# A change to a kernel

A Trainium2 kernel in raw Bass. Each change is traced through the code before it is run; then its result is given, and at the end why.

## The inputs

The reference program's inputs, by name, type and shape:

~~~text
L0_attn_x: float32 [4, 1024, 128]
L0_attn_Wq: float32 [128, 128]
L0_attn_bq: float32 [128]
L0_attn_Wk: float32 [128, 128]
L0_attn_bk: float32 [128]
L0_attn_Wv: float32 [128, 128]
L0_attn_bv: float32 [128]
L0_attn_Wo: float32 [128, 128]
L0_attn_bo: float32 [128]
L0_attn_rel_emb: float32 [32, 16]
L0_ffn_q_node_w: float32 [15, 128]
L0_ffn_q_node_b: float32 [15]
L0_ffn_q_w1: float32 [16, 128, 64]
L0_ffn_q_b1: float32 [16, 64]
L0_ffn_q_w2: float32 [16, 64, 128]
L0_ffn_q_b2: float32 [16, 128]
L0_ffn_k_node_w: float32 [15, 128]
L0_ffn_k_node_b: float32 [15]
L0_ffn_k_w1: float32 [16, 128, 64]
L0_ffn_k_b1: float32 [16, 64]
L0_ffn_k_w2: float32 [16, 64, 128]
L0_ffn_k_b2: float32 [16, 128]
L0_ffn_v_node_w: float32 [15, 128]
L0_ffn_v_node_b: float32 [15]
L0_ffn_v_w1: float32 [16, 128, 64]
L0_ffn_v_b1: float32 [16, 64]
L0_ffn_v_w2: float32 [16, 64, 128]
L0_ffn_v_b2: float32 [16, 128]
L1_attn_Wq: float32 [128, 128]
L1_attn_Wk: float32 [128, 128]
L1_attn_Wv: float32 [128, 128]
L1_ffn_W_r: float32 [128, 128]
L1_ffn_W_k: float32 [128, 128]
L1_ffn_W_v: float32 [128, 128]
L1_ffn_mu_r: float32 [128]
L1_ffn_mu_k: float32 [128]
~~~

## The kernel

This version passes the check below. Parts that the changes do not touch are left out, as marked.

~~~python
from contextlib import ExitStack
import concourse.bass as bass
from concourse import mybir
ALU = mybir.AluOpType
ACT = mybir.ActivationFunctionType
AXX = mybir.AxisListType.X
F32, F32R = mybir.dt.float32, mybir.dt.float32r
BF16 = mybir.dt.bfloat16
P = 128
B = 4
T = 1024
D = 128
HEADS = 16
HD = D // HEADS
NT = B * T // P
TPB = T // P
CH = 512
TPC = CH // P
CPB = T // CH
NCH = B * T // CH
EPS = 1e-5
# ... lines 22 to 40 left out
PAIRS = 6
# ... lines 42 to 48 left out
class Mem:
    def __init__(self, nc, ctx, tag):
        self.nc, self.ctx, self.tag = nc, ctx, tag
    def sb(self, name, shape, dt=F32):
        return self.ctx.enter_context(self.nc.sbuf_tensor(f"{self.tag}_{name}", shape, dt))
    def ps(self, name, shape, dt=F32):
        return self.ctx.enter_context(self.nc.psum_tensor(f"{self.tag}_{name}", shape, dt))
# ... lines 56 to 107 stand in the diff
        for t in range(TPC):
            last = pe.transpose(out[:, t * P:(t + 1) * P], self.xn[:, c % 2, t, :], identf[:, :])
        last.then_inc(self.xn_turned, 1)
def project_heads(nc, m, g, w, ins=None):
    first = ins is not None
    norm = Norm(m, g["x"])
# ... lines 114 to 117 left out
    psT = [m.ps(f"psT{u}", [P, CH]) for u in range(2)]
    psQK = [m.ps(f"psQK{u}", [P, 2, CH]) for u in range(2)]
    psV = [m.ps(f"psV{u}", [P, CH]) for u in range(2)]
# ... lines 121 to 124 left out
    if first:
        squares = ["L0_attn_Wq", "L0_attn_Wk", "L0_attn_Wv", "L0_attn_Wo", "L1_ffn_W_r", "L1_ffn_W_k", "L1_ffn_W_v"]
        wnat = m.sb("wnat", [P, 7, D])
        nodes_nat = m.sb("nodes_nat", [FF * NODES, D])
# ... lines 129 to 144 left out
    with nc.Block() as block:
        @block.sync
        def _(sp):
            def load_x(c):
                src = bass.AP(ins["L0_attn_x"].tensor, c * CH * D, [[D, P], [P * D, TPC], [1, D]])
                sp.dma_start(g["x"][:, c * TPC:(c + 1) * TPC, :], src).then_inc(x_loaded[c], 16)
            def opening():
# ... lines 152 to 154 left out
                for i in range(4):
                    sp.dma_start(wnat[:, i, :], ins[squares[i]]).then_inc(heads_loaded, 16)
                load_x(1)
                for i in range(4, 7):
                    sp.dma_start(wnat[:, i, :], ins[squares[i]]).then_inc(rest_loaded, 16)
# ... lines 160 to 167 left out
                for half in (0, HALF):
                    sp.dma_start(g["masks"][HALF - half:P - half, 1, :, :], g["masks"][half:half + HALF, 0, :, :]).then_inc(masks_swapped, 16)
# ... lines 170 to 175 left out
            def store(c, part, ready):
                sp.wait_ge(ready, 2 * c + 2)
                u = c % BUFS
                at = c // CPB * (PAIRS * P * T) + c % CPB * CH
# ... lines 180 to 199 left out
        def _(dve):
# ... lines 201 to 216 left out
            def values(c):
# ... lines 218 to 220 left out
                if first:
                    bv = g["bv"][:, :]
                    bv = bass.AP(bv.tensor, bv.offset, [list(bv.ap[0]), [0, TPC], [HD, HEADS], [1, HD]])
                    dve.tensor_tensor(v_all, vin, bv, ALU.add).then_inc(v_taken, 1)
# ... lines 225 to 233 left out
            for k in range(NCH + 2):
                if k < NCH:
                    norm.refine(dve, k)
                if k == 0 and first:
                    dve.wait_ge(heads_turned, 1)
                    dve.tensor_copy(g["w_a"][:, :, :], psQK[1][:, 0, :].rearrange("p (i d) -> p i d", d=D)).then_inc(heads_copied, 1)
# ... lines 240 to 245 left out
        def _(pool):
            if first:
                pool.memset(g["identf"][:, :], 0.0).then_inc(made, 1)
# ... lines 249 to 260 left out
            def bias(c):
                if c == 0:
                    pool.wait_ge(bo_loaded, 16)
                pool.wait_ge(norm.xn_ready, c + 1)
                xs = g["x"][:, c * TPC:(c + 1) * TPC, :]
                pool.tensor_tensor(xs, xs, g["bo"][:, :].unsqueeze(1).to_broadcast([P, TPC, D]), ALU.add).then_inc(x_biased, 1)
# ... lines 267 to 274 left out
        def _(act):
            def turned(c):
                act.wait_ge(norm.xn_turned, c + 1)
                if c >= 2:
                    act.wait_ge(v_done, c - 1)
                act.activation(xnT[:, c % 2, :], psT[c % 2][:, :], ACT.Copy).then_inc(xnT_ready, 1)
            def high(c, i):
# ... lines 282 to 285 left out
                if first:
                    act.activation(out, src, ACT.Identity, bias=g["bias_qk"][:, i:i + 1]).then_inc(hi_ready, 1)
                else:
                    act.activation(out, src, ACT.Copy, scale=HEAD_SCALE if i == 0 else 1.0).then_inc(hi_ready, 1)
            def middle(c, i):
                act.wait_ge(rest_ready, 2 * c + i + 1)
                act.activation(parts[c % BUFS][:, i, 1, :], rest[:, c % 2, i, :], ACT.Copy).then_inc(mid_ready, 1)
            if first:
# ... lines 294 to 298 left out
                act.activation(erow[:, :], psV[1][0:HEADS, 0:ERW], ACT.Exp, scale=HEAD_SCALE).then_inc(erow_ready, 1)
            norm.take_root(act, 0)
            for k in range(NCH + 2):
# ... lines 302 to 309 left out
                if k == 0 and first:
                    act.wait_ge(rest_turned, 1)
                    act.activation(g["w_d"][:, :, :], psQK[1][:, 1, 0:3 * D].rearrange("p (i d) -> p i d", d=D), ACT.Copy).then_inc(rest_copied, 1)
                    act.activation(g["node_wT"][:, 0:FF * NODES], psQK[1][:, 1, 3 * D:3 * D + FF * NODES], ACT.Copy).then_inc(rest_copied, 1)
# ... lines 314 to 321 left out
        def _(pe):
            def turn(c):
                if c >= 2:
                    pe.wait_ge(xnT_ready, c - 1)
                norm.turn(pe, c, psT[c % 2], g["identf"])
            def project(c):
                pe.wait_ge(xnT_ready, c + 1)
                if c == 0 and first:
                    pe.wait_ge(heads_copied, 1)
                if c == 1 and first:
                    pe.wait_ge(rest_copied, 2)
                    pe.wait_ge(erow_ready, 1)
                for i in range(2):
                    if c >= 2:
                        pe.wait_ge(rest_ready, 2 * (c - 2) + i + 1)
                    pe.matmul(psQK[c % 2][:, i, :], w[:, i, :], xnT[:, c % 2, :], start=True, stop=True).then_inc(qk_done, 1)
                if c >= 2:
                    pe.wait_ge(v_taken, c - 1)
                for t in range(TPC):
                    last = pe.matmul(psV[c % 2][:, t * D:(t + 1) * D], xnT[:, c % 2, t * P:(t + 1) * P], w[:, 2, :], start=True, stop=True)
                last.then_inc(v_done, 1)
# ... lines 343 to 351 left out
            if first:
# ... lines 353 to 355 left out
                pe.transpose(psQK[1][:, 1, 3 * D:3 * D + FF * NODES], nodes_nat[:, :], g["identf"][0:FF * NODES, 0:FF * NODES]).then_inc(rest_turned, 1)
# ... lines 357 to 360 left out
class Ring:
    def __init__(self, order, heads, banks):
        self.order, self.heads, self.banks = order, heads, banks
# ... lines 364 to 373 left out
def load_parts(sp, tile, src, n, done):
    at = (n % B) * PAIRS * P * T + (n // B) * HD * T
    for r in (0, HALF):
        sp.dma_start(tile[r:r + PROWS, :], bass.AP(src.tensor, at, [[P * T, PAIRS], [T, HD], [1, T]])).then_inc(done, 16)
# ... lines 378 to 382 left out
def attend_causal(nc, m, g):
# ... lines 384 to 397 left out
    def place(kb, qb):
        for unit, pieces in enumerate(PIECES):
            at = unit * CH
# ... lines 401 to 428 left out
    with nc.Block() as block:
# ... lines 430 to 460 left out
        def _(dve):
            for u in range(BUFS):
                dve.memset(kS[u][:, :], 1.0).then_inc(cleared, 1)
            for n in range(NG):
                p = n % 2
                for i, blocks in enumerate(MAXIMA):
                    dve.wait_ge(maxima_done, n * NM + i + 1)
                    at = 0
# ... lines 469 to 481 left out
                dve.tensor_scalar(nm[:, p, 0, :], mx[:, p, :], -1.0, None, ALU.mult).then_inc(nm_hi, 1)
                dve.wait_ge(nm_hi, n + 1)
                dve.scalar_tensor_tensor(nm[:, p, 1, :], mx[:, p, :], -1.0, nm[:, p, 0, :], ALU.mult, ALU.subtract).then_inc(nm_ready, 1)
        @block.gpsimd
        def _(pool):
# ... lines 487 to 498 left out
            for n in range(NG):
                pr = probs[n % 2]
                for kb, unit in zip(NEAR_ORDER, NEAR_AFTER):
# ... lines 502 to 504 left out
                    pool.tensor_tensor(pr[:, a:a + w], pr[:, a:a + w], bass.AP(eb.tensor, eb.offset + NEAR - 1, [list(eb.ap[0]), [-1, w]]),
                                       ALU.mult).then_inc(near_done, 1)
# ... lines 507 to 509 left out
        def _(act):
            def take_rows(n):
# ... lines 512 to 514 left out
                act.activation(mrow[n % 2][:, :], ring.bank(ring.rows(n))[0:SHIFTS * TPB, 0:P], ACT.Copy).then_inc(slot_taken, 1)
            def take_o(n):
# ... lines 517 to 519 left out
                act.activation(oT[n % 2][:, :], psO[:, 0:2 * P], ACT.Copy).then_inc(o_taken, 1)
# ... lines 521 to 537 left out
        def _(pe):
# ... lines 539 to 542 left out
            def maxima(n, i):
# ... lines 544 to 550 left out
                ps = psM[k % 2]
                at = 0
# ... lines 553 to 573 left out
            def scores(n, unit):
# ... lines 575 to 579 left out
                ps, r = ring.bank(i), ring.row(i)
                at = 0
# ... lines 582 to 638 left out
def attend_full(nc, m, g):
# ... lines 640 to 666 left out
    with nc.Block() as block:
# ... lines 668 to 708 left out
        def _(pool):
# ... lines 710 to 732 left out
            for n in range(NG):
# ... lines 734 to 736 left out
                for kb in range(TPB):
                    pool.wait_ge(slot_taken, ring.index(n, (kb, kb * P // CH)) + 1)
                    pool.tensor_tensor(masked[n % 2][:, kb, :], probs[n % 2][:, kb, kb * P:(kb + 1) * P], g["tri"][:, 0:P],
                                       ALU.mult).then_inc(near_done, 1)
        @block.scalar
        def _(act):
            def take_rows(n):
# ... lines 744 to 746 left out
                act.activation(mrow[n % 2][:, :], ring.bank(ring.rows(n))[0:SHIFTS * TPB, 0:P], ACT.Copy).then_inc(slot_taken, 1)
            def take_o(n):
# ... lines 749 to 751 left out
                act.activation(oT[n % 2][:, :], psO[:, 0:2 * P], ACT.Copy).then_inc(o_taken, 1)
# ... lines 753 to 770 left out
        def _(pe):
# ... lines 772 to 802 left out
            def values(n, kb):
# ... lines 804 to 825 left out
                if kb in (3, 7):
                    half = kb // 4
# ... lines 828 to 876 left out
class Gather:
    def __init__(self, nc, m, g):
        self.g = g
        self.den, self.rden = m.sb("den", [P, B, P]), m.sb("rden", [P, B, P])
        self.num = [m.sb(f"num{i}", [P, T]) for i in range(2)]
        self.inv = [m.sb(f"inv{i}", [P, T]) for i in range(2)]
        self.den_loaded = [m.sem(f"den_loaded{b}") for b in range(B)]
        self.rden_stored = [m.sem(f"rden_stored{b}") for b in range(B)]
        self.loaded = [m.sem(f"heads_loaded{b}") for b in range(B)]
        self.rden_ready, self.att_ready = m.sem("rden_ready"), m.sem("att_ready")
# ... lines 887 to 889 left out
    def divide(self, pool, c, att):
        b = c // CPB
        if c % CPB == 0:
            pool.wait_ge(self.loaded[b], 32)
        num, inv = (t[b % 2][:, :] for t in (self.num, self.inv))
        at, step = (0, 2 * P) if c % CPB == 0 else ((TPC - 1) * 2 * P + P, -2 * P)
        num, inv = (bass.AP(t.tensor, t.offset + at, [list(t.ap[0]), [step, TPC], [1, P]]) for t in (num, inv))
        pool.tensor_tensor(att.rearrange("p (t w) -> p t w", w=P), num, inv, ALU.mult).then_inc(self.att_ready, 1)
# ... lines 898 to 916 left out
    def load_num(self, sp, b):
        o = self.g["o_dram"].tensor
        sp.dma_start(self.num[b % 2][:, :], bass.AP(o, b * (VW * T), [[B * VW * T, HEADS], [T, HD], [1, T]])).then_inc(self.loaded[b], 16)
    def load_inv(self, sp, b):
        sp.wait_ge(self.rden_stored[b], 16)
# ... lines 922 to 929 stand in the diff
    limit = m.sb("limit", [P, NN])
    bits = m.sb("bits", [P, 2, TPC, NN, 2], BF16)
    way = [m.sb(f"way{d}", [P, TPC * TREES, 2 ** (d + 1)], BF16) for d in range(1, DEPTH - 1)]
    sel = m.sb("sel", [P, 2, TPC, SELROW], BF16)
    b2f, b2d = m.sb("b2f", [P, FF, D]), m.sb("b2d", [P, FF, D])
    b2s = m.sb("b2s", [P, PARTS, FF, D], BF16)
    psY = [m.ps(f"psY{u}", [P, TPC, D]) for u in range(2)]
    psT = [m.ps(f"psT{u}", [P, CH]) for u in range(2)]
    psN = [m.ps(f"psN{u}", [P, TPC, NN]) for u in range(2)]
    psL = [m.ps(f"psL{u}", [P, CH], BF16) for u in range(2)]
    projected, added, limit_ready = m.sem("projected"), m.sem("added"), m.sem("limit_ready")
# ... lines 941 to 949 left out
    with nc.Block() as block:
        @block.sync
        def _(sp):
# ... lines 953 to 959 left out
            gather.load(sp)
# ... lines 961 to 965 left out
            gather.load_rest(sp, 2)
            load_weights(1)
            gather.load_rest(sp, 3)
# ... lines 969 to 982 left out
        def _(pool):
            def divide(c):
                if c >= AHEAD:
                    pool.wait_ge(projected, c - AHEAD + 1)
                gather.divide(pool, c, att[:, c % AHEAD, :])
# ... lines 988 to 997 left out
            def split_second_bias():
# ... lines 999 to 1007 left out
                for i, (rows, at, part) in enumerate(((slice(0, SELROW), 0, 0), (slice(SELROW, P), 0, 1), (slice(SELROW, P), 1, 2))):
                    pool.wait_ge(b2p_done, i + 1)
                    pool.tensor_copy(g["b2p"][rows, at, :, :], b2s[rows, part, :, :]).then_inc(b2p_done, 1)
                pool.wait_ge(b2p_done, 4)
            pool.memset(b2f[:, :, :], 0.0).then_inc(b2_cleared, 1)
            for c in range(AHEAD):
                divide(c)
            for k in range(NCH):
                if k + AHEAD < NCH:
                    divide(k + AHEAD)
# ... lines 1018 to 1023 left out
        def _(dve):
            def add(c):
                xs = g["x"][:, c * TPC:(c + 1) * TPC, :]
                dve.wait_ge(projected, c + 1)
                dve.tensor_tensor(xs, psY[c % 2][:, :, :], xs, ALU.add).then_inc(added, 1)
                dve.wait_ge(added, c + 1)
                norm.statistics(dve, c)
            def route(c):
                u = c % 2
                dve.wait_ge(noded, c + 1)
                if c >= 2:
                    dve.wait_ge(sel_ready, c - 1)
                for side, op in ((1, ALU.is_ge), (0, ALU.is_lt)):
                    dve.tensor_tensor(bits[:, u, :, :, side], psN[u][:, :, :], limit[:, :].unsqueeze(1).to_broadcast([P, TPC, NN]), op).then_inc(bits_ready, 1)
                dve.wait_ge(bits_ready, 2 * c + 2)
                taken = bits[:, u, :, :, :]
                def turns(d):
                    return bass.AP(taken.tensor, taken.offset + 2 * (2 ** d - 1), [list(taken.ap[0]), [2 * NODES, TPC * TREES], [2, 2 ** d], [1, 2]])
                def reached(t, step, count):
                    return bass.AP(t.tensor, t.offset, [list(t.ap[0]), [step, TPC * TREES], [1, count], [0, 2]])
                def children(t):
                    return t.rearrange("p k (n s) -> p k n s", s=2)
                if c >= 1:
                    dve.wait_ge(way_ready[1], c)
                dve.tensor_tensor(children(way[0][:, :, :]), reached(taken, 2 * NODES, 2), turns(1), ALU.mult).then_inc(way_ready[0], 1)
                dve.wait_ge(way_ready[0], c + 1)
                if c >= 1:
                    dve.wait_ge(sel_ready, c)
                dve.tensor_tensor(children(way[1][:, :, :]), reached(way[0][:, :, :], 4, 4), turns(2), ALU.mult).then_inc(way_ready[1], 1)
                dve.wait_ge(way_ready[1], c + 1)
                if c >= 2:
                    dve.wait_ge(sel_turned, c - 1)
                leaf = sel[:, u, :, :].rearrange("p t (f n s) -> p (t f) n s", f=TREES, s=2)
                dve.tensor_tensor(leaf, reached(way[1][:, :, :], 8, 8), turns(3), ALU.mult).then_inc(sel_ready, 1)
            for b in range(B):
# ... lines 1059 to 1071 stand in the diff
                act.wait_ge(norm.xn_turned, c + 1)
                if c >= 2:
                    act.wait_ge(noded, c - 1)
                    act.wait_ge(low_done, c - 1)
                act.activation(xnT[:, c % 2, :], psT[c % 2][:, :], ACT.Copy).then_inc(xnT_ready, 1)
                act.activation(g["x_hi"][:, c * CH:(c + 1) * CH], psT[c % 2][:, :], ACT.Copy).then_inc(high_ready, 1)
            def selected(c):
                act.wait_ge(sel_turned, c + 1)
# ... lines 1080 to 1094 stand in the diff
                pe.wait_ge(gather.att_ready, c + 1)
                if c >= 2:
                    pe.wait_ge(added, c - 1)
                for t in range(TPC):
                    last = pe.matmul(psY[c % 2][:, t, :], att[:, c % AHEAD, t * P:(t + 1) * P], g["w_a"][:, 3, :], start=True, stop=True)
                last.then_inc(projected, 1)
            def turn(c):
                if c >= 2:
                    pe.wait_ge(high_ready, c - 1)
                norm.turn(pe, c, psT[c % 2], g["identf"])
            def nodes(c):
                pe.wait_ge(xnT_ready, c + 1)
                if c >= 2:
                    pe.wait_ge(bits_ready, 2 * (c - 1))
                for t in range(TPC):
                    last = pe.matmul(psN[c % 2][:, t, :], xnT[:, c % 2, t * P:(t + 1) * P], g["node_wT"][:, :], start=True, stop=True)
                last.then_inc(noded, 1)
            def select(c):
                pe.wait_ge(sel_ready, c + 1)
                if c >= 2:
                    pe.wait_ge(sel_taken, c - 1)
                for t in range(TPC):
                    for r in (0, SELROW):
                        last = pe.transpose(psL[c % 2][r:r + SELROW, t * P:(t + 1) * P], sel[:, c % 2, t, :], g["identb"][:, :], tile_position=(0, r))
# ... lines 1119 to 1133 stand in the diff
    LAG = 3
    CHUNKS = FF * NCH
    TILES = CHUNKS * HID
    hid = [m.sb(f"hid{i}", [P, CH]) for i in range(NT_)]
    hid_hi = [m.sb(f"hid_hi{i}", [P, CH], F32R) for i in range(NH)]
# ... lines 1139 to 1143 left out
    psH = [m.ps(f"psH{i}", [P, CH]) for i in range(NP)]
    psO = [m.ps(f"psO{i}", [P, CH]) for i in range(2)]
    psV = m.ps("psV", [P, CH])
# ... lines 1147 to 1151 left out
    with nc.Block() as block:
# ... lines 1153 to 1173 left out
        def _(pe):
            def hidden(n):
# ... lines 1176 to 1183 left out
                ps = psH[n % NP]
                pe.matmul(ps[:, :], w1_hi[:, rows], g["x_hi"][:, toks], start=True, stop=False)
                pe.matmul(ps[:, :], w1_hi[:, rows], g["x_lo"][:, toks], start=False, stop=False)
                pe.matmul(ps[:, :], w1_lo[:, rows], g["x_hi"][:, toks], start=False, stop=True).then_inc(hidden_done, 1)
            def output(n):
# ... lines 1189 to 1192 left out
                ps = psO[c % 2]
# ... lines 1194 to 1196 left out
                pe.matmul(ps[:, :], w2_hi[:, rows], hid_hi[n % NH][:, :], start=i == 0, stop=False)
# ... lines 1198 to 1202 left out
                pe.matmul(ps[:, :], w2_hi[:, rows], hid_lo[n % NH][:, :], start=False, stop=i == HID - 1).then_inc(used, 1)
            def turn(k):
                pe.wait_ge(out_taken, (FF - 1) * NCH + k + 1)
                if k >= 1:
                    pe.wait_ge(v_taken, k)
                for t in range(TPC):
                    last = pe.transpose(psV[:, t * P:(t + 1) * P], vT[:, t * P:(t + 1) * P], g["identf"][:, :])
                last.then_inc(v_turned, 1)
# ... lines 1211 to 1220 left out
        def _(act):
            def take(c):
                f, k = c // NCH, c % NCH
                act.wait_ge(used, (c + 1) * HID)
                if f < FF - 1:
                    act.activation(g["qkT"][:, f, k * CH:(k + 1) * CH], psO[c % 2][:, :], ACT.Copy).then_inc(out_taken, 1)
                else:
                    if k >= 1:
                        act.wait_ge(v_turned, k)
                    act.activation(vT[:, :], psO[c % 2][:, :], ACT.Copy).then_inc(out_taken, 1)
            def keep(k):
                act.wait_ge(v_turned, k + 1)
                act.activation(g["v_tok"][:, k * TPC:(k + 1) * TPC, :], psV[:, :].rearrange("p (t d) -> p t d", t=TPC), ACT.Copy).then_inc(v_taken, 1)
            for n in range(TILES):
# ... lines 1235 to 1237 left out
                act.activation(hid_hi[n % NH][:, :], hid[n % NT_][:, :], ACT.Relu).then_inc(hi_ready, 1)
# ... lines 1239 to 1246 left out
        def _(dve):
            def choose(n):
# ... lines 1249 to 1256 left out
                dve.scalar_tensor_tensor(hid[n % NT_][:, :], psH[n % NP][:, :], g["b1"][:, f, i:i + 1], chosen[d % NM][:, e, :],
                                         ALU.add, ALU.mult).then_inc(hid_ready, 1)
# ... lines 1259 to 1269 left out
def attend_wide(nc, m, g):
# ... lines 1271 to 1273 left out
    turned = [m.sb(f"turned{i}", [P, T]) for i in range(2)]
    mx, nmx, den, rden = m.sb("mx", [P, 2]), m.sb("nmx", [P, 2]), m.sb("den", [P, 2]), m.sb("rden", [P, 2])
    psS = [m.ps(f"psS{i}", [P, T]) for i in range(2)]
    psT = m.ps("psT", [P, 2, CH])
    psY = m.ps("psY", [P, CH])
    q_staged, scored, max_taken, shift_ready = m.sem("q_staged"), m.sem("scored"), m.sem("max_taken"), m.sem("shift_ready")
    exp_done, flipped, valued, added, rden_ready = (m.sem(n) for n in ("exp_done", "flipped", "valued", "added", "rden_ready"))
# ... lines 1281 to 1285 left out
    with nc.Block() as block:
        @block.tensor
        def _(pe):
# ... lines 1289 to 1298 left out
            def turn(b, qb, first):
                n = b * TPB + qb
                pe.wait_ge(exp_done, n + 1)
                for h in range(2):
                    if not first or qb:
                        pe.wait_ge(flip_taken[h], n)
                    for k in range(4):
                        kb = 4 * h + k
                        last = pe.transpose(psT[:, h, k * P:(k + 1) * P], probs[qb % 2][:, kb * P:(kb + 1) * P], g["identf"][:, :])
                    last.then_inc(flipped, 1)
            def value(b, qb, first):
                n = b * TPB + qb
                if not first or qb:
                    pe.wait_ge(added, n)
# ... lines 1313 to 1336 left out
        def _(dve):
            def body(b, first):
                def shift(qb):
# ... lines 1340 to 1346 left out
                    dve.tensor_scalar(nmx[:, p:p + 1], mx[:, p:p + 1], -SC, None, ALU.mult).then_inc(shift_ready, 1)
                def flip(qb):
                    n = b * TPB + qb
                    dve.wait_ge(flipped, 2 * n + 2)
                    dve.tensor_copy(turned[qb % 2][:, CH:T], psT[:, 1, :]).then_inc(flip_taken[1], 1)
                def finish(qb):
                    n = b * TPB + qb
                    p = qb % 2
                    if not first or qb >= 1:
                        dve.wait_ge(added, n)
# ... lines 1357 to 1359 left out
                    dve.scalar_tensor_tensor(g["x"][:, b * TPB + qb, :], psY[:, 0:D], rden[:, p:p + 1], g["x"][:, b * TPB + qb, :],
                                             ALU.mult, ALU.add).then_inc(added, 1)
                shift(0)
                shift(1)
                for qb in range(TPB):
                    flip(qb)
                    if qb + 2 < TPB:
                        shift(qb + 2)
# ... lines 1368 to 1370 left out
        def _(act):
            def body(b, first):
                def exponentials(qb):
                    n = b * TPB + qb
                    p = qb % 2
                    act.wait_ge(shift_ready, n + 1)
# ... lines 1377 to 1379 left out
                    act.activation(probs[p][:, :], psS[p][:, :], ACT.Exp, bias=nmx[:, p:p + 1], scale=SC,
                                   accum_out=den[:, p:p + 1]).then_inc(exp_done, 1)
                exponentials(0)
                for qb in range(TPB):
                    n = b * TPB + qb
                    act.wait_ge(flipped, 2 * n + 1)
                    if not first or qb >= 2:
                        act.wait_ge(valued, n - 1)
                    act.activation(turned[qb % 2][:, 0:CH], psT[:, 0, :], ACT.Copy).then_inc(flip_taken[0], 1)
                    if qb + 1 < TPB:
# ... lines 1390 to 1397 stand in the diff
    prev = m.sb("prev", [P, 2, 2, CH])
    mix = m.sb("mix", [P, 2, 2, CH])
# ... lines 1400 to 1412 stand in the diff
        return c // CPB, c % CPB * CH
    with nc.Block() as block:
        @block.sync
        def _(sp):
            gather.load(sp)
            gather.load_rest(sp, 2)
            gather.load_rest(sp, 3)
            for c in range(NCH):
                sp.wait_ge(out_ready, c + 1)
                dst = bass.AP(out.tensor, c * (CH * D), [[D, P], [P * D, TPC], [1, D]])
# ... lines 1423 to 1426 left out
        def _(pool):
            def divide(c):
                if c >= AHEAD:
                    pool.wait_ge(att_turned, c - AHEAD + 1)
                gather.divide(pool, c, att[:, c % AHEAD, :])
            def squares(c):
                u = c % 2
                pool.wait_ge(relu_done, c + 1)
                if c >= 2:
                    pool.wait_ge(wide_done, c - 1)
                pool.tensor_tensor(kact[:, u, :], krelu[:, u, :], krelu[:, u, :], ALU.mult).then_inc(kact_ready, 1)
            def result(c):
                u = c % 2
                pool.wait_ge(gated_ready, c + 1)
                if c >= 2:
# ... lines 1442 to 1467 stand in the diff
                    last = dve.scalar_tensor_tensor(mix[:, u, i, :], xT[:, b, 1 + at:1 + at + CH], g["mu"][:, i:i + 1], prev[:, u, i, :],
                                                    ALU.mult, ALU.add)
                last.then_inc(mix_ready, 1)
            def gated_values(c):
                u = c % 2
                dve.wait_ge(gate_ready, c + 1)
                dve.wait_ge(wide_done, c + 1)
                if c >= 2:
                    dve.wait_ge(out_ready, c - 1)
                dve.tensor_tensor(gated[:, u, :], psV[u][:, :], gate[:, u, :], ALU.mult).then_inc(gated_ready, 1)
            dve.tensor_scalar(omm[:, :], g["mu"][:, :], -1.0, 1.0, ALU.mult, ALU.add).then_inc(mu_ready, 1)
            dve.memset(xT[:, :, 0:1], 0.0).then_inc(edges_ready, 1)
# ... lines 1480 to 1501 stand in the diff
                    act.wait_ge(mu_ready, 1)
# ... lines 1503 to 1558 stand in the diff
                pe.wait_ge(kact_ready, c + 1)
                if c >= 2:
                    pe.wait_ge(gated_ready, c - 1)
# ... lines 1562 to 1578 stand in the diff
        gm = Mem(nc, ctx, "g")
        g = {
            "x": gm.sb("x", [P, NT, D]),
            "identf": gm.sb("identf", [P, P]), "identb": gm.sb("identb", [P, P], BF16),
            "w_a": gm.sb("w_a", [P, 4, D]), "w_c": gm.sb("w_c", [P, 3, D]), "w_d": gm.sb("w_d", [P, 3, D]),
            "node_wT": gm.sb("node_wT", [P, TREES * NODES]), "node_b": gm.sb("node_b", [P, TREES * NODES]),
            "bias_qk": gm.sb("bias_qk", [P, 2]), "bv": gm.sb("bv", [P, D]), "bo": gm.sb("bo", [P, D]),
# ... lines 1586 to 1597 left out
        g["w1"], g["w2"] = gm.sb("w1", [P, FF, LEAVES * LW]), gm.sb("w2", [P, FF, HID, D])
        g["b2p"] = gm.sb("b2p", [P, 2, FF, D], BF16)
# ... lines 1600 to 1608 left out
        with ExitStack() as two:
            m2 = Mem(nc, two, "two")
            g["x_hi"], g["x_lo"] = m2.sb("x_hi", [P, B * T], F32R), m2.sb("x_lo", [P, B * T], F32R)
            g["qkT"], g["v_tok"] = m2.sb("qkT", [P, 2, B * T]), m2.sb("v_tok", [P, NT, D])
            g["wp"] = [[m2.sb(f"w{k + 1}{part}", [P, LEAVES * LW], F32R) for part in ("hi", "lo")] for k in range(2)]
            phase("route", add_projected, ins)
            phase("trees", trees)
            phase("wide", attend_wide)
# ... lines 1617 to 1654 left out
~~~

## The check

Each version is built for the chip and then run in the instruction-level simulator with its race detector on. The run must end, and the outputs must be finite and agree with the reference within bounds. A version can fail by a data race, a semaphore race, a deadlock, NaN or inf, wrong values, a read of memory that it has not written, or a refusal by the build. The simulator fills memory that was never written with NaN and refuses most reads of bytes that still belong to an earlier tile. The race detector takes semaphore waits and drains, with what follows from them, as order. Queue order serves between TensorE's matmuls and transposes, except in the row-tile case below; on another engine it does not order a compute instruction's write after an earlier compute instruction's read, whatever the distance. It also counts as data races, when nothing orders them, two engines on one PSUM bank and 32-partition quadrant, reads included; two matmuls from different row tiles of one tiling mode into one bank and quadrant; and two Pool instructions in which different Q7 cores both read or both write the same 16 partitions, the cores being counted from each operand's start partition. A wait on an engine's compute instruction covers its earlier compute instructions. Most reads of SBUF or PSUM bytes last written under another tensor's name are refused, padding included.

## Change 1, to the kernel above

~~~diff
--- before.py
+++ after.py
@@ -56,52 +56,53 @@
     def sem(self, name):
         return self.nc.alloc_semaphore(name=f"{self.tag}_{name}")
 class Norm:
-    def __init__(self, m, x):
-        self.x = x
-        self.stats, self.mv = m.sb("stats", [P, 2, TPC, 6]), m.sb("mv", [P, 2, TPC, 2])
-        self.var, self.root = m.sb("var", [P, 2, TPC]), m.sb("root", [P, 2, TPC])
-        self.inv, self.half = m.sb("inv", [P, 2, TPC]), m.sb("half", [P, 2, TPC])
-        self.shift, self.xn = m.sb("shift", [P, 2, TPC]), m.sb("xn", [P, 2, TPC, D])
+    def __init__(self, m, x, group=1):
+        self.x, self.group = x, group
+        cols = group * TPC
+        self.stats, self.mv = m.sb("stats", [P, 2, TPC, 6]), m.sb("mv", [P, 2, cols, 2])
+        self.var, self.root = m.sb("var", [P, 2, cols]), m.sb("root", [P, 2, cols])
+        self.inv, self.half = m.sb("inv", [P, 2, cols]), m.sb("half", [P, 2, cols])
+        self.shift, self.xn = m.sb("shift", [P, 2, cols]), m.sb("xn", [P, 2, TPC, D])
         self.stats_done, self.means_done, self.var_ready = m.sem("stats_done"), m.sem("means_done"), m.sem("var_ready")
         self.root_ready, self.inverted, self.halved = m.sem("root_ready"), m.sem("inverted"), m.sem("halved")
         self.scaled, self.inv_ready, self.shift_ready = m.sem("scaled"), m.sem("inv_ready"), m.sem("shift_ready")
         self.xn_ready, self.xn_turned = m.sem("xn_ready"), m.sem("xn_turned")
     def statistics(self, dve, c):
-        u = c % 2
+        j, at = c // self.group, c % self.group * TPC
         for t in range(TPC):
-            dve.bn_stats(self.stats[:, u, t, :], self.x[:, c * TPC + t, :]).then_inc(self.stats_done, 1)
+            dve.bn_stats(self.stats[:, c % 2, t, :], self.x[:, c * TPC + t, :]).then_inc(self.stats_done, 1)
         dve.wait_ge(self.stats_done, (c + 1) * TPC)
         for t in range(TPC):
-            dve.bn_aggr(self.mv[:, u, t, :], self.stats[:, u, t, :]).then_inc(self.means_done, 1)
-        dve.wait_ge(self.means_done, (c + 1) * TPC)
-        dve.tensor_scalar(self.var[:, u, :], self.mv[:, u, :, 1], EPS, None, ALU.add).then_inc(self.var_ready, 1)
-    def take_root(self, act, c):
-        u = c % 2
-        act.wait_ge(self.var_ready, c + 1)
-        act.activation(self.root[:, u, :], self.var[:, u, :], ACT.Sqrt).then_inc(self.root_ready, 1)
-    def refine(self, dve, c):
-        u = c % 2
+            dve.bn_aggr(self.mv[:, j % 2, at + t, :], self.stats[:, c % 2, t, :]).then_inc(self.means_done, 1)
+        if c % self.group == self.group - 1:
+            dve.wait_ge(self.means_done, (c + 1) * TPC)
+            dve.tensor_scalar(self.var[:, j % 2, :], self.mv[:, j % 2, :, 1], EPS, None, ALU.add).then_inc(self.var_ready, 1)
+    def take_root(self, act, j):
+        act.wait_ge(self.var_ready, j + 1)
+        act.activation(self.root[:, j % 2, :], self.var[:, j % 2, :], ACT.Sqrt).then_inc(self.root_ready, 1)
+    def refine(self, dve, j):
+        u = j % 2
         r, t = self.inv[:, u, :], self.half[:, u, :]
-        if c >= 2:
-            dve.wait_ge(self.xn_ready, c - 1)
-        dve.wait_ge(self.root_ready, c + 1)
+        if j >= 2:
+            dve.wait_ge(self.xn_ready, (j - 1) * self.group)
+        dve.wait_ge(self.root_ready, j + 1)
         dve.reciprocal(r, self.root[:, u, :]).then_inc(self.inverted, 1)
-        dve.wait_ge(self.inverted, c + 1)
+        dve.wait_ge(self.inverted, j + 1)
         dve.scalar_tensor_tensor(t, r, -0.5, r, ALU.mult, ALU.mult).then_inc(self.halved, 1)
-        dve.wait_ge(self.halved, c + 1)
+        dve.wait_ge(self.halved, j + 1)
         dve.tensor_tensor(t, t, self.var[:, u, :], ALU.mult).then_inc(self.scaled, 1)
-        dve.wait_ge(self.scaled, c + 1)
+        dve.wait_ge(self.scaled, j + 1)
         dve.scalar_tensor_tensor(r, t, 1.5, r, ALU.add, ALU.mult).then_inc(self.inv_ready, 1)
-        dve.wait_ge(self.inv_ready, c + 1)
+        dve.wait_ge(self.inv_ready, j + 1)
         dve.scalar_tensor_tensor(self.shift[:, u, :], self.mv[:, u, :, 0], -1.0, r, ALU.mult, ALU.mult).then_inc(self.shift_ready, 1)
     def apply(self, act, c):
-        u = c % 2
-        act.wait_ge(self.shift_ready, c + 1)
+        u, j, at = c % 2, c // self.group, c % self.group * TPC
+        act.wait_ge(self.shift_ready, j + 1)
         if c >= 2:
             act.wait_ge(self.xn_turned, c - 1)
         for t in range(TPC):
             last = act.activation(self.xn[:, u, t, :], self.x[:, c * TPC + t, :], ACT.Identity,
-                                  bias=self.shift[:, u, t:t + 1], scale=self.inv[:, u, t:t + 1])
+                                  bias=self.shift[:, j % 2, at + t:at + t + 1], scale=self.inv[:, j % 2, at + t:at + t + 1])
         last.then_inc(self.xn_ready, 1)
     def turn(self, pe, c, out, identf):
         pe.wait_ge(self.xn_ready, c + 1)
@@ -922,8 +923,8 @@
         r = self.g["r_dram"].tensor
         sp.dma_start(self.inv[b % 2][:, :], bass.AP(r, b * T, [[B * T, HEADS], [0, HD], [1, T]])).then_inc(self.loaded[b], 16)
 def add_projected(nc, m, g, ins):
-    norm, gather = Norm(m, g["x"]), Gather(nc, m, g)
-    AHEAD = 3
+    norm, gather = Norm(m, g["x"], 2), Gather(nc, m, g)
+    AHEAD = 4
     NN = TREES * NODES
     att = m.sb("att", [P, AHEAD, CH])
     xnT = m.sb("xnT", [P, 2, CH])
@@ -1059,13 +1060,16 @@
                 gather.reciprocal(dve, b)
             dve.wait_ge(limit_ready, 1)
             add(0)
-            for k in range(NCH + 1):
-                if k < NCH:
-                    norm.refine(dve, k)
-                if k + 1 < NCH:
-                    add(k + 1)
-                if k >= 1:
-                    route(k - 1)
+            add(1)
+            for j in range(NCH // 2 + 1):
+                if 2 * j < NCH:
+                    norm.refine(dve, j)
+                for c in (2 * j + 2, 2 * j + 3):
+                    if c < NCH:
+                        add(c)
+                for c in (2 * j - 2, 2 * j - 1):
+                    if c >= 0:
+                        route(c)
         @block.scalar
         def _(act):
             def turned(c):
@@ -1080,15 +1084,17 @@
                 act.activation(g["selT"][:, c * CH:(c + 1) * CH], psL[c % 2][:, :], ACT.Copy).then_inc(sel_taken, 1)
             act.activation(limit[:, :], g["node_b"][:, :], ACT.Copy, scale=-1.0).then_inc(limit_ready, 1)
             norm.take_root(act, 0)
-            for k in range(NCH + 1):
-                if k < NCH:
-                    norm.apply(act, k)
-                if k + 1 < NCH:
-                    norm.take_root(act, k + 1)
-                if k < NCH:
-                    turned(k)
-                if k >= 1:
-                    selected(k - 1)
+            for j in range(NCH // 2 + 1):
+                if 2 * j < NCH:
+                    norm.apply(act, 2 * j)
+                    norm.apply(act, 2 * j + 1)
+                    turned(2 * j)
+                    turned(2 * j + 1)
+                if 2 * j + 2 < NCH:
+                    norm.take_root(act, j + 1)
+                if j >= 1:
+                    selected(2 * j - 2)
+                    selected(2 * j - 1)
         @block.tensor
         def _(pe):
             def project(c):
@@ -1119,15 +1125,18 @@
                 last.then_inc(sel_turned, 1)
             project(0)
             project(1)
-            for k in range(NCH + 1):
-                if k < NCH:
-                    turn(k)
-                if k + 2 < NCH:
-                    project(k + 2)
-                if k < NCH:
-                    nodes(k)
-                if k >= 1:
-                    select(k - 1)
+            for j in range(NCH // 2 + 1):
+                for c in (2 * j, 2 * j + 1):
+                    if c < NCH:
+                        turn(c)
+                for c in (2 * j + 2, 2 * j + 3):
+                    if c < NCH:
+                        project(c)
+                for c in (2 * j, 2 * j + 1):
+                    if c < NCH:
+                        nodes(c)
+                    if c >= 2:
+                        select(c - 2)
 def trees(nc, m, g):
     NH, NT_, NM, NP = 4, 3, 3, 5
     HALF_HID = HID // 2
@@ -1390,8 +1399,8 @@
                         exponentials(qb + 1)
             batches(act, body)
 def finish_layers(nc, m, g, out):
-    norm, gather = Norm(m, g["x"]), Gather(nc, m, g)
-    AHEAD = 3
+    norm, gather = Norm(m, g["x"], 2), Gather(nc, m, g)
+    AHEAD = 4
     att = m.sb("att", [P, AHEAD, CH])
     xT = m.sb("xT", [P, B, 1 + T])
     omm = m.sb("omm", [P, 2])
@@ -1400,13 +1409,13 @@
     krelu, kact = m.sb("krelu", [P, 2, CH]), m.sb("kact", [P, 2, CH])
     gate, gated = m.sb("gate", [P, 2, CH]), m.sb("gated", [P, 2, CH])
     res = m.sb("res", [P, 2, TPC, D])
-    psA = [m.ps(f"psA{u}", [P, TPC, D]) for u in range(2)]
-    psT = [m.ps(f"psT{u}", [P, CH]) for u in range(2)]
-    psK, psR = m.ps("psK", [P, CH]), m.ps("psR", [P, CH])
+    psA, psT = m.ps("psA", [P, TPC, D]), m.ps("psT", [P, CH])
+    psK = [m.ps(f"psK{u}", [P, CH]) for u in range(2)]
+    psR = [m.ps(f"psR{u}", [P, CH]) for u in range(2)]
     psV = [m.ps(f"psV{u}", [P, CH]) for u in range(2)]
-    names = ["att_turned", "added", "xT_ready", "edges_ready", "mu_ready", "prev_ready", "mix_ready", "keys_done",
+    names = ["att_turned", "added", "xT_ready", "edges_ready", "mu_ready", "prev_r_ready", "prev_k_ready", "mix_ready", "keys_done",
              "relu_done", "kact_ready", "gates_done", "gate_ready", "wide_done", "gated_ready", "out_ready"]
-    (att_turned, added, xT_ready, edges_ready, mu_ready, prev_ready, mix_ready, keys_done,
+    (att_turned, added, xT_ready, edges_ready, mu_ready, prev_r_ready, prev_k_ready, mix_ready, keys_done,
      relu_done, kact_ready, gates_done, gate_ready, wide_done, gated_ready, out_ready) = (m.sem(n) for n in names)
     out_stored = [m.sem(f"out_stored{u}") for u in range(2)]
     def span(c):
@@ -1442,26 +1451,41 @@
                     pool.wait_ge(out_stored[u], (c // 2) * 16)
                 pool.tensor_tensor(res[:, u, :, :], gated[:, u, :].rearrange("p (t d) -> p t d", d=D), g["x"][:, c * TPC:(c + 1) * TPC, :],
                                    ALU.add).then_inc(out_ready, 1)
+            def earlier_r(c):
+                b, at = span(c)
+                pool.wait_ge(xT_ready, c + 1)
+                if c == 0:
+                    pool.wait_ge(mu_ready, 1)
+                    pool.wait_ge(edges_ready, 1)
+                if c >= 2:
+                    pool.wait_ge(mix_ready, c - 1)
+                pool.tensor_scalar(prev[:, c % 2, 0, :], xT[:, b, at:at + CH], omm[:, 0:1], None, ALU.mult).then_inc(prev_r_ready, 1)
             for c in range(AHEAD):
                 divide(c)
-            for k in range(NCH + 3):
-                if k + AHEAD < NCH:
-                    divide(k + AHEAD)
-                if 0 <= k - 2 < NCH:
-                    squares(k - 2)
-                if 0 <= k - 3 < NCH:
-                    result(k - 3)
+            for j in range(NCH // 2 + 1):
+                for c in (2 * j, 2 * j + 1):
+                    if c >= 2:
+                        squares(c - 2)
+                    if c < NCH:
+                        earlier_r(c)
+                for c in (2 * j + AHEAD, 2 * j + AHEAD + 1):
+                    if c < NCH:
+                        divide(c)
+                for c in (2 * j - 2, 2 * j - 1):
+                    if c >= 0:
+                        result(c)
         @block.vector
         def _(dve):
             def add(c):
                 xs = g["x"][:, c * TPC:(c + 1) * TPC, :]
                 dve.wait_ge(att_turned, c + 1)
-                dve.tensor_tensor(xs, psA[c % 2][:, :, :], xs, ALU.add).then_inc(added, 1)
+                dve.tensor_tensor(xs, psA[:, :, :], xs, ALU.add).then_inc(added, 1)
                 dve.wait_ge(added, c + 1)
                 norm.statistics(dve, c)
             def mixes(c):
                 u, (b, at) = c % 2, span(c)
-                dve.wait_ge(prev_ready, c + 1)
+                dve.wait_ge(prev_r_ready, c + 1)
+                dve.wait_ge(prev_k_ready, c + 1)
                 if c >= 2:
                     dve.wait_ge(gates_done, c - 1)
                 for i in range(2):
@@ -1480,22 +1504,26 @@
             for b in range(B):
                 gather.reciprocal(dve, b)
             add(0)
-            for k in range(NCH + 3):
-                if k < NCH:
-                    norm.refine(dve, k)
-                if k + 1 < NCH:
-                    add(k + 1)
-                if 0 <= k - 1 < NCH:
-                    mixes(k - 1)
-                if 0 <= k - 3 < NCH:
-                    gated_values(k - 3)
+            add(1)
+            for j in range(NCH // 2 + 1):
+                if 2 * j < NCH:
+                    norm.refine(dve, j)
+                for c in (2 * j + 2, 2 * j + 3):
+                    if c < NCH:
+                        add(c)
+                for c in (2 * j - 2, 2 * j - 1):
+                    if c >= 0:
+                        gated_values(c)
+                for c in (2 * j, 2 * j + 1):
+                    if c < NCH:
+                        mixes(c)
         @block.scalar
         def _(act):
             def turned(c):
                 b, at = span(c)
                 act.wait_ge(norm.xn_turned, c + 1)
-                act.activation(xT[:, b, 1 + at:1 + at + CH], psT[c % 2][:, :], ACT.Copy).then_inc(xT_ready, 1)
-            def earlier(c):
+                act.activation(xT[:, b, 1 + at:1 + at + CH], psT[:, :], ACT.Copy).then_inc(xT_ready, 1)
+            def earlier_k(c):
                 b, at = span(c)
                 act.wait_ge(xT_ready, c + 1)
                 if c == 0:
@@ -1503,56 +1531,56 @@
                     act.wait_ge(edges_ready, 1)
                 if c >= 2:
                     act.wait_ge(mix_ready, c - 1)
-                for i in range(2):
-                    last = act.activation(prev[:, c % 2, i, :], xT[:, b, at:at + CH], ACT.Copy, scale=omm[:, i:i + 1])
-                last.then_inc(prev_ready, 1)
+                act.activation(prev[:, c % 2, 1, :], xT[:, b, at:at + CH], ACT.Copy, scale=omm[:, 1:2]).then_inc(prev_k_ready, 1)
             def relu(c):
                 act.wait_ge(keys_done, c + 1)
                 if c >= 2:
                     act.wait_ge(kact_ready, c - 1)
-                act.activation(krelu[:, c % 2, :], psK[:, :], ACT.Relu).then_inc(relu_done, 1)
+                act.activation(krelu[:, c % 2, :], psK[c % 2][:, :], ACT.Relu).then_inc(relu_done, 1)
             def sigmoid(c):
                 act.wait_ge(gates_done, c + 1)
                 if c >= 2:
                     act.wait_ge(gated_ready, c - 1)
-                act.activation(gate[:, c % 2, :], psR[:, :], ACT.Sigmoid).then_inc(gate_ready, 1)
+                act.activation(gate[:, c % 2, :], psR[c % 2][:, :], ACT.Sigmoid).then_inc(gate_ready, 1)
             norm.take_root(act, 0)
-            for k in range(NCH + 2):
-                if k < NCH:
-                    norm.apply(act, k)
-                if 0 <= k - 2 < NCH:
-                    relu(k - 2)
-                if k + 1 < NCH:
-                    norm.take_root(act, k + 1)
-                if k < NCH:
-                    turned(k)
-                if 0 <= k - 2 < NCH:
-                    sigmoid(k - 2)
-                if k < NCH:
-                    earlier(k)
+            for j in range(NCH // 2 + 1):
+                if 2 * j < NCH:
+                    norm.apply(act, 2 * j)
+                    norm.apply(act, 2 * j + 1)
+                for c in (2 * j, 2 * j + 1):
+                    if c >= 2:
+                        relu(c - 2)
+                    if c < NCH:
+                        turned(c)
+                        earlier_k(c)
+                if j >= 1:
+                    sigmoid(2 * j - 2)
+                    sigmoid(2 * j - 1)
+                if 2 * j + 2 < NCH:
+                    norm.take_root(act, j + 1)
         @block.tensor
         def _(pe):
             def untransposed(c):
                 pe.wait_ge(gather.att_ready, c + 1)
-                if c >= 2:
-                    pe.wait_ge(added, c - 1)
+                if c >= 1:
+                    pe.wait_ge(added, c)
                 for t in range(TPC):
-                    last = pe.transpose(psA[c % 2][:, t, :], att[:, c % AHEAD, t * P:(t + 1) * P], g["identf"][:, :])
+                    last = pe.transpose(psA[:, t, :], att[:, c % AHEAD, t * P:(t + 1) * P], g["identf"][:, :])
                 last.then_inc(att_turned, 1)
             def turn(c):
-                if c >= 2:
-                    pe.wait_ge(xT_ready, c - 1)
-                norm.turn(pe, c, psT[c % 2], g["identf"])
+                if c >= 1:
+                    pe.wait_ge(xT_ready, c)
+                norm.turn(pe, c, psT, g["identf"])
             def keys(c):
                 u = c % 2
                 pe.wait_ge(mix_ready, c + 1)
-                if c >= 1:
-                    pe.wait_ge(relu_done, c)
-                pe.matmul(psK[:, :], g["w_d"][:, 1, :], mix[:, u, 1, :], start=True, stop=True).then_inc(keys_done, 1)
-                if c >= 1:
-                    pe.wait_ge(gate_ready, c)
+                if c >= 2:
+                    pe.wait_ge(relu_done, c - 1)
+                pe.matmul(psK[c % 2][:, :], g["w_d"][:, 1, :], mix[:, u, 1, :], start=True, stop=True).then_inc(keys_done, 1)
+                if c >= 2:
+                    pe.wait_ge(gate_ready, c - 1)
                 for t in range(TPC):
-                    last = pe.matmul(psR[:, t * P:(t + 1) * P], mix[:, u, 0, t * P:(t + 1) * P], g["w_d"][:, 0, :], start=True, stop=True)
+                    last = pe.matmul(psR[u][:, t * P:(t + 1) * P], mix[:, u, 0, t * P:(t + 1) * P], g["w_d"][:, 0, :], start=True, stop=True)
                 last.then_inc(gates_done, 1)
             def wide(c):
                 u = c % 2
@@ -1562,17 +1590,23 @@
                 for t in range(TPC):
                     last = pe.matmul(psV[u][:, t * P:(t + 1) * P], kact[:, u, t * P:(t + 1) * P], g["w_d"][:, 2, :], start=True, stop=True)
                 last.then_inc(wide_done, 1)
-            untransposed(0)
-            untransposed(1)
-            for k in range(NCH + 2):
-                if k < NCH:
-                    turn(k)
-                if k + 2 < NCH:
-                    untransposed(k + 2)
-                if 0 <= k - 2 < NCH:
-                    wide(k - 2)
-                if 0 <= k - 1 < NCH:
-                    keys(k - 1)
+            for c in range(3):
+                untransposed(c)
+            for j in range(NCH // 2 + 1):
+                if 2 * j < NCH:
+                    turn(2 * j)
+                if 2 * j + 3 < NCH:
+                    untransposed(2 * j + 3)
+                if 2 * j < NCH:
+                    turn(2 * j + 1)
+                if j >= 1:
+                    wide(2 * j - 2)
+                    wide(2 * j - 1)
+                if 2 * j < NCH:
+                    keys(2 * j)
+                    keys(2 * j + 1)
+                if 2 * j + 4 < NCH:
+                    untransposed(2 * j + 4)
 def build(nc, ins, out, phases=99):
     ctx = ExitStack()
     with ctx:
~~~

### Trace

1. The diff, in order.
   - `Norm` gains `group`. `mv`, `var`, `root`, `inv`, `half` and `shift` become `group*TPC` wide, double-buffered by `j % 2`; `stats` and `xn` stay per chunk.
   - `add_projected`: group 2, `AHEAD` 4, DVE, ACT and PE loops over pairs.
   - `finish_layers`: the same. `psA` and `psT` become single; `psK` and `psR` become double; `prev_ready` splits into `prev_r_ready` (Pool) and `prev_k_ready` (ACT); all four compute loops are paired.
   - Constants: NCH = 8, TPC = 4, CPB = 2.

2. `stats` reuse. `bn_stats` of chunk 2 overwrites slot 0, which `bn_aggr` of chunk 0 read. Even chunks no longer wait on `means_done`; is the read ordered? Chunk 1 waits `means_done` ≥ 8, after chunk 0's four and its own four, and precedes chunk 2 on DVE. Chunk 4's overwrite follows chunk 3's wait for 16. `bn_aggr` itself waits `stats_done`. Closed for both slots.

3. `mv` and `var` reuse. In loop j, `add(2j+2)` writes `mv[(j+1)%2]`, last read by the `shift` operation of `refine(j-1)`, whose `shift_ready` DVE never waits on. `refine(j)` stands between and waits `inverted` ≥ j+1, an increment from a DVE instruction after that `shift`. A wait covers the engine's earlier instructions, so the read is finished. The same wait covers `var`'s DVE reader; its ACT reader is covered by `root_ready`.

4. `inv`, `half`, `shift` and `root`. `refine(2)` waits `xn_ready` ≥ (2-1)*2 = 2, which covers chunks 0 and 1, all the readers of pair 0. `refine(3)` waits for 4. `take_root(2)` overwrites `root[0]`; it waits `var_ready` ≥ 3, issued after `refine(1)`, hence after `refine(0)`'s reciprocal and DVE's wait for it. Column `at + t` runs 0–3 for even chunks and 4–7 for odd ones. With group 1, `c % 1 == 0` makes every chunk publish `var`, so `project_heads` keeps its old behaviour.

5. `add_projected`, first trips.
   - PE does project 0 and 1; DVE does add 0 and 1 (`var_ready` 1); ACT takes root 0; DVE refines 0.
   - ACT applies 0 and 1, the PE turns both, then project(2) and project(3) need `added` 1 and 2, already reached.
   - add(2) and add(3) give `var_ready` 2; ACT reaches `take_root(1)` after turned(1).
   - nodes(0) and nodes(1) need only `xnT_ready`.

6. Middle trip j=1.
   - turn(2) and turn(3) need `xn_ready` 3 and 4, from `refine(1)` with root 2.
   - project(4) and project(5) free DVE's add(4) and add(5), after which route(0) and route(1) run. PE nodes(2) waits `bits_ready` 2, from route(0), whose add prerequisites precede nodes(2) on the PE. select(0) waits `sel_ready` 1, nodes(3) waits for 4 bits, and select(1) follows.
   - ACT `take_root(2)` needs add(5), then selected(0) and selected(1). At j=2 route(2) needs `sel_turned` 1, already there; select(2) needs `sel_taken` 1.
   - At j=4 only route 6/7, select 6/7 and selected 6/7 remain. No cycle in the printed waits.

7. Buffers there. `att` slot c%4: `divide(4)` waits `projected` ≥ 1, covering project(0). `psY` waits `added` c-1, `psN` waits `bits_ready` 2(c-1), `psT` waits `high_ready` c-1, `xnT` waits `noded` and `low_done`. Each reaches back two chunks, matching its two slots. The lines holding Pool's low part are left out; `turned(2)` needs `low_done` 1, and the printed `divide(4)` ahead of it needs only `projected` 1 and its load.

8. `finish_layers` PSUM. One bank each for `psA` and `psT`, two each for `psK`, `psR` and `psV`: 8 banks, which matches the eight 2 KiB banks per partition in the Trainium skill's PSUM page. Single `psA`: `untransposed(c)` waits `added` ≥ c, so add(c-1) has finished reading. Single `psT`: `turn(c)` waits `xT_ready` ≥ c, and `turned` is its only reader. `psK[u]` and `psR[u]` wait `relu_done` and `gate_ready` at c-1, covering chunk c-2.

9. Liveness, j=0. The PE does untransposed 0, 1, 2 with `added` 1 and 2 from the opening adds; turn(0); untransposed(3) waiting `added` 3. Could add(2) be stuck behind the PE? It needs `att_turned` 3 and `refine(0)`, both independent of turn(0). turn(1) needs `xT_ready` 1. ACT runs turned 0, earlier_k 0, turned 1, earlier_k 1; Pool runs earlier_r 0 and 1, then divide 4 and 5. mixes 0 and 1 and keys 0 and 1 follow; untransposed(4) has `added` 4 and `att_ready` 5.

10. j=1.
   - `refine(1)`, apply 2 and 3, relu(0), turn(2), turned(2).
   - untransposed(5) needs `added` 5: add(4) has `att_turned` 5 from untransposed(4). turn(3) needs `xT_ready` 3.
   - Pool squares(0) needs relu(0); earlier_r(2) needs `xT_ready` 3 and `mix_ready` 1; squares(1) needs relu(1), which precedes turned(3).
   - wide 0 and 1, sigmoid 0 and 1, gated 0 and 1, then mixes 2 and 3, keys 2 and 3. keys(2) waits on mixes(2), which waits on gated values fed by wides issued earlier on the PE.
   - untransposed(6) waits `att_ready` 7; divide(6) follows earlier_r(3) and needs only `att_turned` 3 and its load.

11. Tail. At j=2 untransposed(7) needs add(6), satisfied by untransposed(6). `gated_values(2)` needs `out_ready` 1, from Pool's j=1 result. At j=3 only turns, wides 4 and 5 and keys 6 and 7 run on the PE. At j=4 relu, squares, wide, sigmoid, gated and result finish chunks 6 and 7. Indices 0–7 each occur once for untransposed, since 2j+4 stops at 6.

12. New Pool write. `pool.tensor_scalar(prev[:, c % 2, 0, :], ..., omm[:, 0:1], None, ALU.mult)` is SBUF to SBUF, so no PSUM operand reaches Pool. `omm` and the zero column come under `mu_ready` and `edges_ready` at chunk 0; at=512 reads column 512, written by the preceding chunk, under `xT_ready` c+1. Does it overwrite `prev` too soon? It waits `mix_ready` c-1, covering mixes(c-2). `mixes` waits both new semaphores, each with one incrementing engine. The scale columns 0 and 1 match the old i. All operands start at partition 0, so Q7 cores keep their own partitions. Whether the builder takes a [P, 1] pointer scalar on Pool is not stated by the Trainium skill; the shape is an ordinary elementwise one.

13. Remaining slots: `mix` waits `gates_done` c-1, after both matmuls reading it; `krelu`, `kact`, `gate` and `gated` keep their c-1 waits. `att` grows 2 KiB per phase and the norm tiles a few hundred bytes; the totals cannot be formed.

14. Every removed wait has a covering one, and the paired loops run through to the end. The riskiest new access is the `mv` overwrite without a `shift_ready` wait, closed by `dve.wait_ge(self.inverted, j + 1)`; next is the single `psA`, closed by `pe.wait_ge(added, c)`. The residue is space and unseen Pool and loader lines. The forecast is a pass.

Verdict before the run: it passes the check (chance of passing: 84 in 100).

### Result

The version passed the check. It also gave the right result on a Trainium2 chip.

## Why change 1 passed

A near version deadlocked:

~~~text
DeadlockException: Deadlock detected!
simulate(): machine quiescent with 46 timeline(s) still parked — deadlock:
  core 0 I-12229: parked on SemWait { wait: SyncWait { sync_type: semaphore, id: 137, ant_name: Some("route_sel_taken"), wait_mode: sem_ge_imm, wait_value: Some(1), wait_reg: None }, receive_overhead_ns: 0 }
  core 0 I-12278: parked on SemWait { wait: SyncWait { sync_type: semaphore, id: 129, ant_name: Some("route_high_ready"), wait_mode: sem_ge_imm, wait_value: Some(5), wait_reg: None }, receive_overhead_ns: 35 }
[cut]
~~~

From that version to this one:

~~~diff
--- before.py
+++ after.py
@@ -1130,12 +1130,12 @@
                     if c < NCH:
                         turn(c)
+                for c in (2 * j + 2, 2 * j + 3):
+                    if c < NCH:
+                        project(c)
                 for c in (2 * j, 2 * j + 1):
-                    if c + 2 < NCH:
-                        project(c + 2)
                     if c < NCH:
                         nodes(c)
-                for c in (2 * j - 2, 2 * j - 1):
-                    if c >= 0:
-                        select(c)
+                    if c >= 2:
+                        select(c - 2)
 def trees(nc, m, g):
     NH, NT_, NM, NP = 4, 3, 3, 5
~~~

The weakest place is the paired order in `add_projected`. On DVE, pass j = 1 runs `add(4)`, `add(5)`, then `route(0)`. On the PE, `nodes(2)` carries `pe.wait_ge(bits_ready, 2 * (c - 1))`, so it needs 2 increments, both from `route(0)`. DVE cannot reach `route(0)` until `add(5)` passes `dve.wait_ge(projected, c + 1)`, that is 6, from `project(5)`.

This version issues `project(4)` and `project(5)` in the loop `for c in (2 * j + 2, 2 * j + 3)` before any `nodes`. `project(5)` needs `added` 4, which pass j = 0 gave.

The near version put `project(c + 2)` and `nodes(c)` in one loop, so `nodes(2)` stood ahead of `project(5)`: the PE waited for `route(0)`, DVE for `project(5)`. That cycle follows from the code; the shown part of the message does not name it. Its entries, `route_sel_taken` 1 and `route_high_ready` 5, are likely downstream, in left-out lines of other engines: the PE itself is stopped at `nodes(2)`. Both wait for increments that cannot come before the stalled `nodes(2)` clears. Moving `select` beside `nodes` is not needed to break this cycle (not run by itself).

The rule is from the code: each engine issues its waits in written order, so a cycle across two engines never clears.

The trace in hindsight. Step 6 decided it: `project(4)` and `project(5)` free `add(4)` and `add(5)`, then `route(0)` runs, and its "add prerequisites precede nodes(2) on the PE". That is the order the near version lacked. Step 14 called the `mv` overwrite the riskiest access; the shown deadlock concerns the project order instead. The result settles three open points: the tiles fit, the builder takes the [P, 1] scalar operand `omm[:, 0:1]` on Pool, and the left-out Pool and loader lines do not stall the run. Step 7 took the left-out low part to be on Pool, which is a guess, and steps 7 and 10 leave the loads to unseen lines.

To carry over. When chunk loops are regrouped into pairs, check on each engine that every producer the other engine needs for the whole pair is issued before the first wait on that engine's later result, as `project(5)` before `nodes(2)` here.
